# A change to a kernel

A Trainium2 kernel in raw Bass. Each change is traced through the code before it is run; then its result is given, and at the end why.

## The inputs

From the reference program:

~~~python
kernel_name = 'mk_cond_resid_d2_seqx_r8_b22b8f'
~~~

The reference program's inputs, by name, type and shape:

~~~text
x: float32 [32, 128, 128]
fside_Bx1x1024x16_0: float32 [32, 1, 128, 16]
cond_1024: float32 [32, 128]
L0_cond_W: float32 [128, 128]
L0_cond_fc_bias: float32 [128]
L1_cond_gate_w: float32 [384, 4]
L1_cond_gate_b: float32 [4]
L1_cond_time_w: float32 [128, 8]
L1_cond_time_b: float32 [8]
L1_cond_ew1: float32 [4, 128, 512]
L1_cond_eb1: float32 [4, 512]
L1_cond_ew2: float32 [4, 512, 128]
L1_cond_eb2: float32 [4, 128]
L1_cond_sw1: float32 [128, 512]
L1_cond_sb1: float32 [512]
L1_cond_sw2: float32 [512, 128]
L1_cond_sb2: float32 [128]
~~~

## The kernel

This version passes the check below. Parts that the changes do not touch are left out, as marked.

~~~python
from contextlib import ExitStack
import concourse.bass as bass
from concourse import mybir
F32 = mybir.dt.float32
F32R = mybir.dt.float32r
ALU = mybir.AluOpType
ACT = mybir.ActivationFunctionType
AX = mybir.AxisListType
def build(nc, x, fside, cond, W, fc_bias, gate_w, gate_b, time_w, time_b,
          ew1, eb1, ew2, eb2, sw1, sb1, sw2, sb2, out):
    B, L, D = x.shape
    R = fside.shape[-1]
    E, _, H = ew1.shape
    NB = 4
    NT = B // NB
    TOK = NB * L
    CH = H // 128
    HEAD = L // 3
    PROP = L - 2 * HEAD
    SEGS = [(0, 0, HEAD), (HEAD, 2 * HEAD, PROP), (HEAD + PROP, HEAD, HEAD)]
    NSEG = len(SEGS)
    NS = E + 1
    SPAN = [(0, L), (0, L), (0, HEAD + PROP), (HEAD, L), (0, L)]
    Z_SCALE = 1.0 / (D * R)
    ZR = NB * R
    UP = 5
    BANK_Y, BANK_OUT, BANK_L0 = 5, 6, 7
    W_ORDER = (0, 2, 1, 4, 3, 6, 5, 8, 7, 9)
    GATE_LINKS = 14
    with ExitStack() as ctx:
        def sb(name, shape, dt=F32):
            return ctx.enter_context(nc.sbuf_tensor(name, shape, dt))
        def sem(name):
            return ctx.enter_context(nc.semaphore(name))
        ps = ctx.enter_context(nc.psum_tensor("ps", [128, 8, 512], F32))
        x_tok = sb("x_tok", [128, 2, NB, D])
        F_raw = sb("F_raw", [128, 2, 2, ZR])
        W_raw = sb("W_raw", [128, D])
        cond_raw = sb("cond_raw", [B, D])
        fcb = sb("fcb", [128, 1])
        sb2_col = sb("sb2_col", [128, 1])
        gate_raw = sb("gate_raw", [128, 3, E])
        gate_b_row = sb("gate_b_row", [128, E])
        time_w_raw = sb("time_w_raw", [128, 2 * E])
        time_b_row = sb("time_b_row", [128, 2 * E])
        eb2_raw = sb("eb2_raw", [E, D])
        b1_col = sb("b1_col", [128, NS, CH])
        W1_raw = sb("W1_raw", [128, NS, H])
        W2_raw = sb("W2_raw", [128, NS, H])
        ident = sb("ident", [128, 128])
        ones = sb("ones", [128, 128])
        zmask_halves = sb("zmask_halves", [128, 2, NB])
        zmask = sb("zmask", [128, NB])
        before = sb("before", [128, NB, E, E])
        WT_hi = sb("WT_hi", [128, D], F32R)
        WT_lo = sb("WT_lo", [128, D], F32R)
        W1_hi = sb("W1_hi", [128, NS, CH, 128], F32R)
        W1_lo = sb("W1_lo", [128, NS, CH, 128], F32R)
        W2_hi = sb("W2_hi", [128, NS, CH, 128], F32R)
        W2_lo = sb("W2_lo", [128, NS, CH, 128], F32R)
        F_hi = sb("F_hi", [128, 2 * ZR], F32R)
        F_lo = sb("F_lo", [128, 2 * ZR], F32R)
        fT = sb("fT", [2 * ZR, D], F32R)
        xT_hi = sb("xT_hi", [128, TOK], F32R)
        xT_lo = sb("xT_lo", [128, TOK], F32R)
        z1 = sb("z1", [2 * ZR, TOK])
        z1_hi = sb("z1_hi", [2 * ZR, TOK], F32R)
        z1_lo = sb("z1_lo", [ZR, TOK], F32R)
        bias0 = sb("bias0", [128, B])
        g0 = sb("g0", [128, TOK])
        x1 = sb("x1", [128, 2, TOK])
        x1_hi = sb("x1_hi", [128, 2, TOK], F32R)
        x1_lo = sb("x1_lo", [128, 2, TOK], F32R)
        tanh_c = sb("tanh_c", [128, B])
        silu2 = sb("silu2", [128, B])
# ... lines 76 to 102 left out
        bias2 = sb("bias2", [128, NSEG, NB])
        h = sb("h", [128, 2, CH, TOK])
        hs_hi = sb("hs_hi", [128, 2, CH, TOK], F32R)
        hs_lo = sb("hs_lo", [128, 2, CH, TOK], F32R)
        outT = sb("outT", [128, TOK])
        out_tok = sb("out_tok", [128, NB, D])
        table_probe = sb("table_probe", [128, 3])
        x_in = [sem("x_in_even"), sem("x_in_odd")]
        F_in = [sem("F_in_even"), sem("F_in_odd")]
        W_in, cond_in, fcb_in, gate_loads_in, bias_in, b1_in = (
            sem("W_in"), sem("cond_in"), sem("fcb_in"), sem("gate_loads_in"), sem("bias_in"), sem("b1_in"))
        w_in = [sem(f"w_in{n}") for n in range(2 * NS)]
        probe_ok, hi4_ok = sem("probe_ok"), sem("hi4_ok")
        const_step, ident_ok, ones_ok, zmask_ok, before_ok = (sem("const_step"), sem("ident_ok"), sem("ones_ok"),
                                                              sem("zmask_ok"), sem("before_ok"))
        bias0_ok, WT_ps, condT_ps, eb2T_ps, WT_hi_ok, WT_lo_ok = (
            sem("bias0_ok"), sem("WT_ps"), sem("condT_ps"), sem("eb2T_ps"), sem("WT_hi_ok"), sem("WT_lo_ok"))
        w_hi_ok = [sem(f"w_hi_ok{n}") for n in range(2 * NS)]
        w_lo_ok = [sem(f"w_lo_ok{n}") for n in range(2 * NS)]
        tanh_c_ok, setup_step, mod_terms_ok, mod_ps, mod_read, silu_ok, eb2T_read = (
            sem("tanh_c_ok"), sem("setup_step"), sem("mod_terms_ok"), sem("mod_ps"), sem("mod_read"),
            sem("silu_ok"), sem("eb2T_read"))
        xT_ps, x_fp_ok, xT_hi_ok, xT_lo_ok = sem("xT_ps"), sem("x_fp_ok"), sem("xT_hi_ok"), sem("xT_lo_ok")
        F_hi_ok, F_lo_ok, fT_ps, fT_hi_ok, fT_lo_ok = (sem("F_hi_ok"), sem("F_lo_ok"), sem("fT_ps"),
                                                       sem("fT_hi_ok"), sem("fT_lo_ok"))
        z_ps, z1_ok, z1_hi_ok, z1_lo_ok = sem("z_ps"), sem("z1_ok"), sem("z1_hi_ok"), sem("z1_lo_ok")
        y0_ps, g0_ok, x1_ok, x1_hi_ok, x1_lo_ok = (sem("y0_ps"), sem("g0_ok"), sem("x1_ok"), sem("x1_hi_ok"),
                                                   sem("x1_lo_ok"))
        gate_fold_ok = sem("gate_fold_ok")
        segsum_ok, gate_terms_ok, logit_ps, logit_read = (sem("segsum_ok"), sem("gate_terms_ok"), sem("logit_ps"),
                                                          sem("logit_read"))
        gate_step, logit_x_ok, tanh_g_ok, w_ok, bias2_ok, x1b_ok = (
            sem("gate_step"), sem("logit_x_ok"), sem("tanh_g_ok"), sem("w_ok"), sem("bias2_ok"), sem("x1b_ok"))
# ... lines 136 to 138 left out
        psL0 = ps[:, BANK_L0, :]
# ... lines 140 to 142 left out
        psFT = ps[:, BANK_OUT, 0:D]
        psOut = ps[:, BANK_OUT, :]
        psY = ps[:, BANK_Y, :]
        HALF = NB // 2 * L
        psY_half = [ps[:, BANK_Y, 0:HALF], ps[:, BANK_L0, 0:HALF]]
        psOut_half = [ps[:, BANK_OUT, 0:HALF], ps[:, 0, 0:HALF]]
        psWT, psCondT, psEb2T = ps[:, 0, 0:D], ps[:, 1, 0:B], ps[:, BANK_Y, 0:E]
# ... lines 150 to 152 left out
        def f32(ap):
            return ap.bitcast(F32)
        def span(ap, s):
            a, z = SPAN[s]
            return ap if z - a == L else ap.rearrange("p (b l) -> p b l", l=L)[:, :, a:z]
        def half(par, s):
            return (NS * par + s) % 2
        def up_bank(s, c):
            a, z = SPAN[s]
            bank = ps[:, (s * CH + c) % UP, 0:NB * (z - a)]
            return bank if z - a == L else bank.rearrange("p (b l) -> p b l", b=NB)
        def arrivals(t, par, each):
            return (t - par) * (each // 2) + each
        def weight(n):
            e = n // 2
            if n % 2 == 0:
                return W1_raw[:, e, :].rearrange("p (m c) -> p c m", c=CH), W1_hi[:, e, :, :], W1_lo[:, e, :, :]
            return W2_raw[:, e, :].rearrange("p (c m) -> p c m", c=CH), W2_hi[:, e, :, :], W2_lo[:, e, :, :]
        def wait_weight_lo(eng, n):
            eng.wait_ge(w_lo_ok[n], 1)
        def make_weight_hi(eng, n):
            eng.wait_ge(w_in[n], 16)
            raw, hi, _ = weight(n)
            eng.tensor_copy(hi, raw).then_inc(w_hi_ok[n], 1)
        def make_weight_lo(eng, n):
            eng.wait_ge(w_hi_ok[n], 1)
            raw, hi, lo = weight(n)
            eng.tensor_tensor(lo, raw, f32(hi), ALU.subtract).then_inc(w_lo_ok[n], 1)
        @block.sync
        def _(sp):
            def load(t, par, segs=SEGS):
                b = t * NB
                for at, src, n in segs:
                    sp.dma_start(x_tok[at:at + n, par, :, :],
                                 x[bass.ds(b, NB), src:src + n, :].rearrange("b l d -> l b d")
                                 ).then_inc(x_in[par], 16)
                for copy in range(2):
                    sp.dma_start(F_raw[:, par, copy, :].rearrange("i (b r) -> i b r", r=R),
                                 fside[bass.ds(b, NB), 0, :, :].rearrange("b i r -> i b r")).then_inc(F_in[par], 16)
            def store(t):
                sp.wait_ge(out_tok_ok, t + 1)
                sp.dma_start(out[bass.ds(t * NB, NB), :, :].rearrange("b l d -> l b d"), out_tok[:, :, :]
                             ).then_inc(out_left, 16)
            def tile(t, par):
                sp.wait_ge(xT_ps, t + 1)
                sp.wait_ge(F_lo_ok, t + 1)
                sp.wait_ge(fT_lo_ok, t + 1)
                load(t + 2, par)
                store(t)
            def load_weight(n):
                e = n // 2
                if n % 2 == 0:
                    sp.dma_start(W1_raw[:, e, :], sw1 if e == 0 else ew1[e - 1]).then_inc(w_in[n], 16)
                else:
                    src = sw2 if e == 0 else ew2[e - 1]
                    sp.dma_start(W2_raw[:, e, :], src.rearrange("(p c) d -> p (c d)", c=CH)).then_inc(w_in[n], 16)
            load(0, 0, SEGS[::2])
            for n in W_ORDER[:3]:
                load_weight(n)
            sp.dma_start(b1_col[:, 1:NS, :], eb1.rearrange("e (p c) -> p e c", c=CH)).then_inc(b1_in, 16)
            sp.dma_start(b1_col[:, 0, :], sb1.rearrange("(p c) -> p c", c=CH)).then_inc(b1_in, 16)
            for dst, src in (
                    (gate_raw[:, :, :], gate_w.rearrange("(g d) e -> d g e", g=3)),
                    (gate_b_row[:, :], gate_b.rearrange("(a e) -> a e", a=1).to_broadcast([128, E])),
                    (time_w_raw[:, :], time_w)):
                sp.dma_start(dst, src).then_inc(gate_loads_in, 16)
            for n in W_ORDER[3:]:
                load_weight(n)
            load(1, 1)
            with sp.Fori(0, NT - 3, 2) as t:
                tile(t, 0)
                tile(t + 1, 1)
            store(NT - 2)
            for g in range(2):
                sp.wait_ge(out_tok_ok, NT + g)
                b = (NT - 1) * NB + g * NB // 2
                sp.dma_start(out[b:b + NB // 2, :, :].rearrange("b l d -> l b d"),
                             out_tok[:, g * NB // 2:(g + 1) * NB // 2, :]).then_inc(out_left, 16)
            sp.wait_ge(out_left, 16 + 16 * (NT + 1))
        @block.gpsimd
        def _(pool):
            n_const = 0
            def chained(ins):
                nonlocal n_const
                n_const += 1
                ins.then_inc(const_step, 1)
                pool.wait_ge(const_step, n_const)
            nc.gpsimd.memset(ones[:, :], 1.0).then_inc(ones_ok, 1)
            nc.gpsimd.memset(table_probe[:, :], 0.0).then_inc(probe_ok, 1)
            chained(nc.gpsimd.memset(ident[:, :], 0.0))
            nc.gpsimd.affine_select(out=ident[:, :], in_=ident[:, :], compare_op=ALU.not_equal, fill=1.0, base=0,
                                    pattern=[[-1, 128]], channel_multiplier=1).then_inc(ident_ok, 1)
            chained(nc.gpsimd.memset(zmask_halves[:, :, :], Z_SCALE))
            chained(nc.gpsimd.affine_select(out=zmask_halves[:, :, :], in_=zmask_halves[:, :, :],
                                            compare_op=ALU.is_ge, fill=0.0, base=0,
                                            pattern=[[-ZR, 2], [-R, NB]], channel_multiplier=1))
            chained(nc.gpsimd.affine_select(out=zmask_halves[:, :, :], in_=zmask_halves[:, :, :],
                                            compare_op=ALU.is_ge, fill=0.0, base=R - 1,
                                            pattern=[[ZR, 2], [R, NB]], channel_multiplier=-1))
            nc.gpsimd.tensor_tensor(zmask[:, :], zmask_halves[:, 0, :], zmask_halves[:, 1, :], ALU.add
                                    ).then_inc(zmask_ok, 1)
            chained(nc.gpsimd.memset(before[:, :, :, :], 1.0))
            nc.gpsimd.affine_select(out=before[:, :, :, :], in_=before[:, :, :, :], compare_op=ALU.is_ge, fill=0.0,
                                    base=-1, pattern=[[0, NB], [1, E], [-1, E]], channel_multiplier=0
                                    ).then_inc(before_ok, 1)
            def xT_low(t, par):
                pool.wait_ge(x_fp_ok, t + 1)
                pool.wait_ge(xT_hi_ok, t + 1)
                nc.gpsimd.tensor_tensor(xT_lo[:, :], x1[:, par, :], f32(xT_hi[:, :]), ALU.subtract
                                        ).then_inc(xT_lo_ok, 1)
            def z1_low(t):
                pool.wait_ge(z1_hi_ok, t + 1)
                nc.gpsimd.tensor_tensor(z1_lo[:, :], z1[0:ZR, :], f32(z1_hi[0:ZR, :]), ALU.subtract
                                        ).then_inc(z1_lo_ok, 1)
            def output_bias(t, par):
                pool.wait_ge(bias2_ok, t + 1)
                xb = x1[:, par, :].rearrange("p (b l) -> p b l", l=L)
                for i, (at, _, n) in enumerate(SEGS):
                    nc.gpsimd.tensor_tensor(xb[:, :, at:at + n], xb[:, :, at:at + n],
                                            bias2[:, i, :].unsqueeze(2).to_broadcast([128, NB, n]),
                                            ALU.add).then_inc(x1b_ok, 1)
            def shared_low(t, par):
                k = NS * t
                for c in range(CH):
                    pool.wait_ge(h_ok, CH * k + c + 1)
                    hf = half(par, 0)
                    nc.gpsimd.tensor_tensor(hs_lo[:, hf, c, :], h[:, hf, c, :], f32(hs_hi[:, hf, c, :]),
                                            ALU.subtract).then_inc(shared_lo_ok, 1)
            def tile(t, par, last=False):
                if not last:
                    xT_low(t + 1, 1 - par)
                    z1_low(t + 1)
                output_bias(t, par)
                if not last:
                    shared_low(t + 1, 1 - par)
# ... lines 288 to 306 left out
        def _(act):
            act.sem_inc(out_left, 16)
            at, src, n = SEGS[1]
            act.dma_start(x_tok[at:at + n, 0, :, :], x[0:NB, src:src + n, :].rearrange("b l d -> l b d")
                          ).then_inc(x_in[0], 16)
            act.dma_start(W_raw[:, :], W).then_inc(W_in, 16)
            act.wait_ge(probe_ok, 1)
            nc.scalar.activation(table_probe[:, 2:3], table_probe[:, 0:1], ACT.Gelu_apprx_tanh)
            act.dma_start(fcb[:, :], fc_bias.rearrange("(p a) -> p a", a=1)).then_inc(fcb_in, 16)
            act.dma_start(cond_raw[:, :], cond).then_inc(cond_in, 16)
            def weight_high(n):
                act.wait_ge(w_in[n], 16)
                raw, hi, _ = weight(n)
                nc.scalar.activation(hi, raw, ACT.Copy).then_inc(w_hi_ok[n], 1)
            def xT_copies(t, par):
                act.wait_ge(xT_ps, t + 1)
                nc.scalar.activation(x1[:, par, :], psL0, ACT.Copy).then_inc(x_fp_ok, 1)
                nc.scalar.activation(xT_hi[:, :], psL0, ACT.Copy).then_inc(xT_hi_ok, 1)
            def fT_high(t):
                act.wait_ge(fT_ps, t + 1)
                nc.scalar.activation(fT[:, :], psFT, ACT.Copy).then_inc(fT_hi_ok, 1)
            def z1_high(t):
                act.wait_ge(z1_ok, t + 1)
                nc.scalar.activation(z1_hi[:, :], z1[:, :], ACT.Copy).then_inc(z1_hi_ok, 1)
            def gelu0(t):
                act.wait_ge(y0_ps, t + 1)
                for b in range(NB):
                    c = slice(b * L, (b + 1) * L)
                    nc.scalar.activation(g0[:, c], psL0[:, c], ACT.Gelu, bias=bias0[:, bass.ds(t * NB + b, 1)]
                                         ).then_inc(g0_ok, 1)
            def preload_gelu(t):
                act.wait_ge(probe_ok, t + 1)
                nc.scalar.activation(table_probe[:, 1:2], table_probe[:, 0:1], ACT.Gelu).then_inc(probe_ok, 1)
            def expert4_high(t, par):
                act.wait_ge(w_ok, t + 1)
                act.wait_ge(h_ok, CH * (NS * t + NS))
                for b in range(NB):
                    c = slice(b * L, (b + 1) * L)
                    hf = half(par, NS - 1)
                    nc.scalar.activation(hs_hi[:, hf, :, c], h[:, hf, :, c], ACT.Copy, scale=w_be[:, b, E - 1:E]
                                         ).then_inc(hi4_ok, 1)
            def gate_tanh(t):
                act.wait_ge(logit_x_ok, t + 1)
                nc.scalar.activation(tanh_g[:, :, :], logit_x[:, :, :], ACT.Tanh, scale=0.5).then_inc(tanh_g_ok, 1)
            def gelu(t, par, s):
                k = NS * t + s
                for c in range(CH):
                    act.wait_ge(up_ps, CH * k + c + 1)
                    hf = half(par, s)
                    dst = span(h[:, hf, c, :], s)
                    ins = nc.scalar.activation(dst, up_bank(s, c), ACT.Gelu_apprx_tanh, bias=b1_col[:, s, c:c + 1])
                    if s == 0:
                        ins = nc.scalar.activation(hs_hi[:, hf, c, :], up_bank(s, c), ACT.Gelu_apprx_tanh,
                                                   bias=b1_col[:, s, c:c + 1])
                    ins.then_inc(h_ok, 1)
            def tile(t, par, last=False):
                if not last:
                    xT_copies(t + 1, 1 - par)
                gelu(t, par, 2)
                if not last:
                    fT_high(t + 1)
                    z1_high(t + 1)
                gelu(t, par, 3)
                if not last:
                    preload_gelu(t + 1)
                    gelu0(t + 1)
                gelu(t, par, 4)
                expert4_high(t, par)
                if not last:
                    gelu(t + 1, 1 - par, 0)
                    gate_tanh(t + 1)
                    gelu(t + 1, 1 - par, 1)
                if last:
                    act.wait_ge(out_left, 16 * t + 16)
                    for g in range(2):
                        act.wait_ge(out_ps, t + g + 1)
                        nc.scalar.activation(out_tok[:, g * NB // 2:(g + 1) * NB // 2, :],
                                             psOut_half[g].rearrange("p (b d) -> p b d", d=D),
                                             ACT.Copy).then_inc(out_tok_ok, 1)
                    return
                act.wait_ge(out_ps, t + 1)
                act.wait_ge(out_left, 16 * t + 16)
                nc.scalar.activation(out_tok[:, :, :], psOut.rearrange("p (b d) -> p b d", d=D),
                                     ACT.Copy).then_inc(out_tok_ok, 1)
            xT_copies(0, 0)
            act.wait_ge(WT_ps, 1)
            nc.scalar.activation(WT_hi[:, :], psWT, ACT.Copy).then_inc(WT_hi_ok, 1)
            fT_high(0)
            weight_high(W_ORDER[0])
            act.wait_ge(condT_ps, 1)
            nc.scalar.activation(tanh_c[:, :], psCondT, ACT.Tanh, scale=0.5).then_inc(tanh_c_ok, 1)
            z1_high(0)
            act.wait_ge(bias0_ok, 1)
            preload_gelu(0)
            gelu0(0)
            nc.scalar.activation(table_probe[:, 2:3], table_probe[:, 0:1], ACT.Gelu_apprx_tanh)
            for n in (4, 6):
                weight_high(n)
            act.wait_ge(b1_in, 32)
            gelu(0, 0, 0)
            weight_high(7)
# ... lines 408 to 410 left out
            weight_high(9)
            with act.Fori(0, NT - 3, 2) as t:
                tile(t, 0)
                tile(t + 1, 1)
# ... lines 415 to 417 left out
        def _(pe):
            def product_hi(dst, w_hi, w_lo, m_hi, start):
                nc.tensor.matmul(dst, w_hi, m_hi, start=start, stop=False)
                nc.tensor.matmul(dst, w_lo, m_hi, start=False, stop=False)
            def product_lo(dst, w_hi, m_lo, stop):
                return nc.tensor.matmul(dst, w_hi, m_lo, start=False, stop=stop)
            def product3(dst, w_hi, w_lo, m_hi, m_lo, start, stop):
                product_hi(dst, w_hi, w_lo, m_hi, start)
                return product_lo(dst, w_hi, m_lo, stop)
            def keep_busy(n):
                for _ in range(n):
                    nc.tensor.matmul(psIdle, ones[:, :], ones[:, :], start=True, stop=True)
            def xT(t, par):
                pe.wait_ge(x_in[par], arrivals(t, par, 16 * NSEG))
                if not isinstance(t, int) or t > 0:
                    pe.wait_ge(logit_read, t)
                for b in range(NB):
                    last = nc.tensor.transpose(psL0[:, b * L:(b + 1) * L], x_tok[:, par, b, :], ident[:, :])
                last.then_inc(xT_ps, 1)
            def low_rank_in(t):
                first = isinstance(t, int) and t == 0
                dst = psZ_first if first else psZ
                pe.wait_ge(F_lo_ok, t + 1)
                if first:
                    pe.wait_ge(xT_hi_ok, t + 1)
                else:
                    pe.wait_ge(xT_lo_ok, t + 1)
                product_hi(dst, F_hi[:, :], F_lo[:, :], xT_hi[:, :], True)
                if first:
                    pe.wait_ge(xT_lo_ok, t + 1)
                product_lo(dst, F_hi[:, :], xT_lo[:, :], True).then_inc(z_ps, 1)
            def transpose_F(t, par):
                nc.tensor.transpose(psFT, F_raw[:, par, :, :].rearrange("i c r -> i (c r)"), ident[:, :]
                                    ).then_inc(fT_ps, 1)
            def layer0(t):
                if not isinstance(t, int) or t > 0:
                    pe.wait_ge(z1_ok, t + 1)
                product3(psL0, WT_hi[:, :], WT_lo[:, :], xT_hi[:, :], xT_lo[:, :], True, False)
                if isinstance(t, int) and t == 0:
                    keep_busy(5)
                pe.wait_ge(fT_lo_ok, t + 1)
                pe.wait_ge(z1_hi_ok, t + 1)
                nc.tensor.matmul(psL0, fT[:, :], z1_hi[:, :], start=False, stop=False)
                pe.wait_ge(z1_lo_ok, t + 1)
                nc.tensor.matmul(psL0, fT[0:ZR, :], z1_lo[:, :], start=False, stop=True).then_inc(y0_ps, 1)
            def gate_sum(t):
                pe.wait_ge(gate_fold_ok, t + 1)
                nc.tensor.matmul(psLogit, ones[:, :], gate_fold[:, :, :], start=True, stop=True).then_inc(logit_ps, 1)
            def up(t, par, s):
                k = NS * t + s
                if not isinstance(t, int) or t == 0:
                    wait_weight_lo(pe, 2 * s)
                if s == 0:
                    pe.wait_ge(x1_hi_ok, t + 1)
                for c in range(CH):
                    n = CH * k + c
                    if not isinstance(n, int) or n >= UP:
                        pe.wait_ge(h_ok, n - UP + 1)
                    product_hi(up_bank(s, c), W1_hi[:, s, c, :], W1_lo[:, s, c, :], span(x1_hi[:, par, :], s), True)
                    if s == 0 and c == 0:
                        pe.wait_ge(x1_lo_ok, t + 1)
                    product_lo(up_bank(s, c), W1_hi[:, s, c, :], span(x1_lo[:, par, :], s), True).then_inc(up_ps, 1)
            def down(t, par, s):
                hf = half(par, s)
# ... lines 482 to 493 left out
            def down_halves(t, par, s):
# ... lines 495 to 498 left out
                for c, g in steps:
# ... lines 500 to 509 left out
                    if s == NS - 1 and c == CH - 1:
                        last.then_inc(down_ok, 1)
            def tile(t, par, last=False):
                down_ = down_halves if last else down
                if not last:
                    xT(t + 1, 1 - par)
                down_(t, par, 0)
                up(t, par, 2)
                if not last:
                    low_rank_in(t + 1)
                    transpose_F(t + 1, 1 - par)
                down_(t, par, 1)
                up(t, par, 3)
                if not last:
                    layer0(t + 1)
                down_(t, par, 2)
                up(t, par, 4)
                down_(t, par, 3)
                if not last:
                    up(t + 1, 1 - par, 0)
                    gate_sum(t + 1)
                down_(t, par, 4)
                if not last:
                    up(t + 1, 1 - par, 1)
                if last:
                    for g in range(2):
                        pe.wait_ge(outT_ok, NSEG * (t + g + 1))
                        for b in range(NB // 2):
                            at = g * HALF + b * L
                            tr = nc.tensor.transpose(psOut_half[g][:, b * D:(b + 1) * D], outT[:, at:at + L],
                                                     ident[:, :])
                        tr.then_inc(out_ps, 1)
                    return
                pe.wait_ge(outT_ok, NSEG * (t + 1))
                for b in range(NB):
                    tr = nc.tensor.transpose(psOut[:, b * D:(b + 1) * D], outT[:, b * L:(b + 1) * L], ident[:, :])
                tr.then_inc(out_ps, 1)
# ... lines 547 to 551 left out
            pe.wait_ge(W_in, 16)
            nc.tensor.transpose(psWT, W_raw[:, :], ident[:, :]).then_inc(WT_ps, 1)
            pe.wait_ge(F_in[0], 32)
            transpose_F(0, 0)
            keep_busy(2)
            low_rank_in(0)
            pe.wait_ge(cond_in, 16)
            nc.tensor.transpose(psCondT, cond_raw[:, :], ident[0:B, 0:B]).then_inc(condT_ps, 1)
            pe.wait_ge(WT_lo_ok, 1)
            layer0(0)
            keep_busy(11)
            pe.wait_ge(bias_in, 16 * 3)
            nc.tensor.transpose(psEb2T, eb2_raw[:, :], ident[0:E, 0:E]).then_inc(eb2T_ps, 1)
            pe.wait_ge(silu_ok, 1)
            up(0, 0, 0)
            pe.wait_ge(fT_lo_ok, 1)
            pe.wait_ge(mod_terms_ok, 1)
            nc.tensor.matmul(psMod, ones[:, :], mod_terms[:, :, :], start=True, stop=True).then_inc(mod_ps, 1)
            gate_sum(0)
            up(0, 0, 1)
            pe.wait_ge(mod_read, 1)
            pe.wait_ge(eb2T_read, 3)
# ... lines 574 to 576 left out
            tile(NT - 2, 0)
            tile(NT - 1, 1, last=True)
        @block.vector
        def _(dve):
            n_setup = 0
            def chained(ins):
                nonlocal n_setup
                n_setup += 1
                ins.then_inc(setup_step, 1)
                dve.wait_ge(setup_step, n_setup)
            def F_split(t, par):
                dve.wait_ge(F_in[par], arrivals(t, par, 32))
                raw = F_raw[:, par, :, :].rearrange("i c r -> i (c r)")
                nc.vector.tensor_copy(F_hi[:, :], raw).then_inc(F_hi_ok, 1)
                dve.wait_ge(F_hi_ok, t + 1)
                nc.vector.tensor_tensor(F_lo[:, :], raw, f32(F_hi[:, :]), ALU.subtract
                                        ).then_inc(F_lo_ok, 1)
            def z1_mask(t):
                dve.wait_ge(z_ps, t + 1)
                src = psZ_first if isinstance(t, int) and t == 0 else psZ
                per_batch = "p (b l) -> p b l"
                nc.vector.tensor_tensor(z1[:, :].rearrange(per_batch, l=L), src.rearrange(per_batch, l=L),
                                        zmask[:, :].unsqueeze(2).to_broadcast([2 * ZR, NB, L]), ALU.mult
                                        ).then_inc(z1_ok, 1)
            def fT_low(t):
                dve.wait_ge(fT_hi_ok, t + 1)
                nc.vector.tensor_tensor(fT[ZR:2 * ZR, :], psFT[ZR:2 * ZR, :], f32(fT[ZR:2 * ZR, :]), ALU.subtract
                                        ).then_inc(fT_lo_ok, 1)
            def residual0(t, par):
                dve.wait_ge(g0_ok, NB * (t + 1))
                xs = x1[:, par, :]
                nc.vector.tensor_tensor(xs, xs, g0[:, :], ALU.add).then_inc(x1_ok, 1)
                dve.wait_ge(x1_ok, t + 1)
                nc.vector.tensor_copy(x1_hi[:, par, :], xs).then_inc(x1_hi_ok, 1)
                dve.wait_ge(x1_hi_ok, t + 1)
                nc.vector.tensor_tensor(x1_lo[:, par, :], xs, f32(x1_hi[:, par, :]), ALU.subtract
                                        ).then_inc(x1_lo_ok, 1)
            def gate_in(t, par):
                x1v = x1[:, par, :].rearrange("p (b l) -> p b l", l=L)
                for i, (at, _, n) in enumerate(SEGS):
                    nc.vector.tensor_reduce(segsum[:, i, :], x1v[:, :, at:at + n], AX.X, ALU.add
                                            ).then_inc(segsum_ok, 1)
                dve.wait_ge(segsum_ok, NSEG * t + NSEG)
# ... lines 620 to 624 left out
                nc.vector.tensor_reduce(gate_fold[:, :, :], gate_terms[:, :, :, :].rearrange("p s b e -> p b e s"),
                                        AX.X, ALU.add).then_inc(gate_fold_ok, 1)
            def linked(ins, t, n):
                ins.then_inc(gate_step, 1)
                dve.wait_ge(gate_step, GATE_LINKS * t + n)
            def gate_logits(t):
# ... lines 631 to 637 left out
                nc.vector.tensor_tensor(logit_x[:, :, :], logit[:, :, :],
                                        top[:, :].unsqueeze(2).to_broadcast([128, NB, E]),
                                        ALU.subtract).then_inc(logit_x_ok, 1)
                logit_e = logit[:, :, :].unsqueeze(3).to_broadcast([128, NB, E, E])
                logit_j = logit[:, :, :].unsqueeze(2).to_broadcast([128, NB, E, E])
# ... lines 643 to 646 left out
            def gate_weights(t):
                dve.wait_ge(tanh_g_ok, t + 1)
                nc.vector.tensor_reduce(rank[:, :, :], greater[:, :, :, :], AX.X, ALU.add)
                linked(nc.vector.tensor_scalar(denom[:, :, :], tanh_g[:, :, :], -1.0, 1.0, ALU.mult, ALU.add), t, 6)
                nc.vector.tensor_scalar(numer[:, :, :], tanh_g[:, :, :], 1.0, None, ALU.add)
                linked(nc.vector.reciprocal(denom[:, :, :], denom[:, :, :]), t, 7)
                nc.vector.tensor_scalar(chosen[:, :, :], rank[:, :, :], 1.5, None, ALU.is_lt)
                linked(nc.vector.tensor_tensor(expd[:, :, :], numer[:, :, :], denom[:, :, :], ALU.mult), t, 8)
                nc.vector.tensor_reduce(sum_all[:, :], expd[:, :, :], AX.X, ALU.add)
                linked(nc.vector.tensor_tensor(exp_top[:, :, :], expd[:, :, :], chosen[:, :, :], ALU.mult), t, 9)
                linked(nc.vector.tensor_reduce(sum_top[:, :], exp_top[:, :, :], AX.X, ALU.add), t, 10)
                linked(nc.vector.scalar_tensor_tensor(sum_top[:, :], sum_all[:, :], 1e-8, sum_top[:, :],
                                                      ALU.mult, ALU.add), t, 11)
                linked(nc.vector.reciprocal(sum_top[:, :], sum_top[:, :]), t, 12)
                nc.vector.tensor_tensor(w_be[:, :, :], exp_top[:, :, :],
                                        sum_top[:, :].unsqueeze(2).to_broadcast([128, NB, E]),
                                        ALU.mult).then_inc(w_ok, 1)
            def output_biases(t):
                for i in range(NSEG):
                    ins = nc.vector.tensor_tensor(bias_terms[:, i, :, :], w_be[:, :, :],
                                                  eb2T[:, i, :].unsqueeze(1).to_broadcast([128, NB, E]), ALU.mult)
                linked(ins, t, 13)
                linked(nc.vector.tensor_reduce(bias2[:, :, :], bias_terms[:, :, :, :], AX.X, ALU.add), t, 14)
                nc.vector.tensor_scalar(bias2[:, :, :], bias2[:, :, :], sb2_col[:, 0:1], None, ALU.add
                                        ).then_inc(bias2_ok, 1)
            def split(t, par, s):
                hf = half(par, s)
                a, z = SPAN[s]
                dve.wait_ge(h_ok, CH * (NS * t + s + 1))
                if s == 1:
                    dve.wait_ge(w_ok, t + 1)
                for b in range(NB if s < E else 0):
                    c = slice(b * L + a, b * L + z)
                    nc.vector.tensor_scalar(hs_hi[:, hf, :, c], h[:, hf, :, c], w_be[:, b, s - 1:s], None,
                                            ALU.mult).then_inc(hi_ok, 1)
                for b in range(NB):
                    c = slice(b * L + a, b * L + z)
                    if s < E:
                        dve.wait_ge(hi_ok, NB * ((E - 1) * t + s - 1) + b + 1)
                    else:
                        dve.wait_ge(hi4_ok, NB * t + b + 1)
                    nc.vector.scalar_tensor_tensor(hs_lo[:, hf, :, c], h[:, hf, :, c], w_be[:, b, s - 1:s],
                                                   f32(hs_hi[:, hf, :, c]), ALU.mult, ALU.subtract
                                                   ).then_inc(lo_ok, 1)
            def tile(t, par, last=False):
                if not last:
                    F_split(t + 1, 1 - par)
                split(t, par, 1)
                if not last:
                    z1_mask(t + 1)
                output_biases(t)
                if not last:
                    fT_low(t + 1)
                split(t, par, 2)
                split(t, par, 3)
                if not last:
                    residual0(t + 1, 1 - par)
                    gate_in(t + 1, 1 - par)
                split(t, par, 4)
                dve.wait_ge(x1b_ok, NSEG * (t + 1))
                if not last:
                    gate_logits(t + 1)
                for g in range(2 if last else 1):
                    dve.wait_ge(down_ok, t + g + 1)
                    cols = slice(g * HALF, (g + 1) * HALF) if last else slice(0, TOK)
                    summed = psY_half[g] if last else psY
                    dst_v, sum_v, x1_v = (ap.rearrange("p (b l) -> p b l", l=L)
                                          for ap in (outT[:, cols], summed, x1[:, par, cols]))
                    for at, dst, n in SEGS:
                        nc.vector.tensor_tensor(dst_v[:, :, dst:dst + n], sum_v[:, :, at:at + n],
                                                x1_v[:, :, at:at + n], ALU.add).then_inc(outT_ok, 1)
                if not last:
                    gate_weights(t + 1)
            F_split(0, 0)
            dve.wait_ge(x_fp_ok, 1)
            dve.wait_ge(xT_hi_ok, 1)
            nc.vector.tensor_tensor(xT_lo[:, :], x1[:, 0, :], f32(xT_hi[:, :]), ALU.subtract).then_inc(xT_lo_ok, 1)
            dve.wait_ge(WT_hi_ok, 1)
            nc.vector.tensor_tensor(WT_lo[:, :], psWT, f32(WT_hi[:, :]), ALU.subtract).then_inc(WT_lo_ok, 1)
            fT_low(0)
            dve.wait_ge(zmask_ok, 1)
            z1_mask(0)
            make_weight_lo(dve, 0)
            dve.wait_ge(tanh_c_ok, 1)
            dve.wait_ge(fcb_in, 16)
            nc.vector.tensor_scalar(bias0[:, :], psCondT, fcb[:, 0:1], None, ALU.add).then_inc(bias0_ok, 1)
            nc.vector.scalar_tensor_tensor(silu2[:, :], tanh_c[:, :], 1.0, psCondT, ALU.add, ALU.mult
                                           ).then_inc(silu_ok, 1)
            dve.wait_ge(z1_hi_ok, 1)
            nc.vector.tensor_tensor(z1_lo[:, :], z1[0:ZR, :], f32(z1_hi[0:ZR, :]), ALU.subtract
                                    ).then_inc(z1_lo_ok, 1)
            make_weight_hi(dve, 2)
            make_weight_lo(dve, 2)
            make_weight_hi(dve, 3)
            residual0(0, 0)
            make_weight_hi(dve, 5)
            dve.wait_ge(gate_loads_in, 16 * 3)
            inv = 1.0 / (HEAD + PROP)
            chained(nc.vector.tensor_scalar(gw_full[:, :], gate_raw[:, 0, :], 1.0 / L, None, ALU.mult))
            chained(nc.vector.scalar_tensor_tensor(gw[:, 0, :], gate_raw[:, 1, :], inv, gw_full[:, :],
                                                   ALU.mult, ALU.add))
            nc.vector.scalar_tensor_tensor(gw[:, 2, :], gate_raw[:, 2, :], inv, gw_full[:, :], ALU.mult, ALU.add)
            chained(nc.vector.scalar_tensor_tensor(gw[:, 1, :], gate_raw[:, 2, :], inv, gw[:, 0, :],
                                                   ALU.mult, ALU.add))
            gate_in(0, 0)
            chained(nc.vector.tensor_scalar(tw[:, :], time_w_raw[:, :], 0.5, None, ALU.mult))
            dve.wait_ge(silu_ok, 1)
            nc.vector.tensor_tensor(mod_terms[:, :, :], silu2[:, :].unsqueeze(2).to_broadcast([128, B, 2 * E]),
                                    tw[:, :].unsqueeze(1).to_broadcast([128, B, 2 * E]), ALU.mult
                                    ).then_inc(mod_terms_ok, 1)
            dve.wait_ge(eb2T_ps, 1)
            for i in range(NSEG):
                nc.vector.tensor_copy(eb2T[:, i, :], psEb2T).then_inc(eb2T_read, 1)
# ... lines 760 to 766 left out
            nc.vector.tensor_tensor(mod[:, :, :], psMod, time_b_row[:, :].unsqueeze(1).to_broadcast([128, B, 2 * E]),
                                    ALU.add).then_inc(mod_read, 1)
            dve.wait_ge(mod_read, 1)
            chained(nc.vector.tensor_scalar(gate_mul[:, :, :], mod[:, :, 0:E], 1.0, None, ALU.add))
# ... lines 771 to 781 left out
_INS = ["x", "fside_Bx1x1024x16_0", "cond_1024", "L0_cond_W", "L0_cond_fc_bias", "L1_cond_gate_w", "L1_cond_gate_b",
        "L1_cond_time_w", "L1_cond_time_b", "L1_cond_ew1", "L1_cond_eb1", "L1_cond_ew2", "L1_cond_eb2",
        "L1_cond_sw1", "L1_cond_sb1", "L1_cond_sw2", "L1_cond_sb2"]
def kernel(**inputs):
# ... lines 786 to 790 left out
    for name in _INS:
        a = np.ascontiguousarray(inputs[name])
        arrays[f"in_{name}"] = a
        args.append(nc.dram_tensor(f"in_{name}", a.shape, mybir.dt.from_np(a.dtype), kind="ExternalInput").ap())
    shape = arrays["in_x"].shape
    args.append(nc.dram_tensor("out_0", shape, F32, kind="ExternalOutput").ap())
# ... lines 797 to 800 left out
~~~

## The check

Each version is built for the chip and then run in the instruction-level simulator with its race detector on. The run must end, and the outputs must be finite and agree with the reference within bounds. A version can fail by a data race, a semaphore race, a deadlock, NaN or inf, wrong values, a read of memory that it has not written, or a refusal by the build. The simulator fills memory that was never written with NaN and refuses most reads of bytes that still belong to an earlier tile. The race detector takes semaphore waits and drains, with what follows from them, as order. Queue order serves between TensorE's matmuls and transposes, except in the row-tile case below; on another engine it does not order a compute instruction's write after an earlier compute instruction's read, whatever the distance. It also counts as data races, when nothing orders them, two engines on one PSUM bank and 32-partition quadrant, reads included; two matmuls from different row tiles of one tiling mode into one bank and quadrant; and two Pool instructions in which different Q7 cores both read or both write the same 16 partitions, the cores being counted from each operand's start partition. A wait on an engine's compute instruction covers its earlier compute instructions. Most reads of SBUF or PSUM bytes last written under another tensor's name are refused, padding included.

## Change 1, to the kernel above

~~~diff
--- before.py
+++ after.py
@@ -23,6 +23,7 @@
     SPAN = [(0, L), (0, L), (0, HEAD + PROP), (HEAD, L), (0, L)]
     Z_SCALE = 1.0 / (D * R)
     ZR = NB * R
+    BIAS_HI, BIAS_LO = ZR, ZR + 32
     UP = 5
     BANK_Y, BANK_OUT, BANK_L0 = 5, 6, 7
     W_ORDER = (0, 2, 1, 4, 3, 6, 5, 8, 7, 9)
@@ -37,6 +38,7 @@
         F_raw = sb("F_raw", [128, 2, 2, ZR])
         W_raw = sb("W_raw", [128, D])
         cond_raw = sb("cond_raw", [B, D])
+        cond_rows = sb("cond_rows", [128, 2, D])
         fcb = sb("fcb", [128, 1])
         sb2_col = sb("sb2_col", [128, 1])
         gate_raw = sb("gate_raw", [128, 3, E])
@@ -49,6 +51,7 @@
         W2_raw = sb("W2_raw", [128, NS, H])
         ident = sb("ident", [128, 128])
         ones = sb("ones", [128, 128])
+        batch_rows = sb("batch_rows", [128, NB])
         zmask_halves = sb("zmask_halves", [128, 2, NB])
         zmask = sb("zmask", [128, NB])
         before = sb("before", [128, NB, E, E])
@@ -61,12 +64,12 @@
         F_hi = sb("F_hi", [128, 2 * ZR], F32R)
         F_lo = sb("F_lo", [128, 2 * ZR], F32R)
         fT = sb("fT", [2 * ZR, D], F32R)
+        fT_bias = sb("fT_bias", [128, D], F32R)
         xT_hi = sb("xT_hi", [128, TOK], F32R)
         xT_lo = sb("xT_lo", [128, TOK], F32R)
         z1 = sb("z1", [2 * ZR, TOK])
         z1_hi = sb("z1_hi", [2 * ZR, TOK], F32R)
-        z1_lo = sb("z1_lo", [ZR, TOK], F32R)
-        bias0 = sb("bias0", [128, B])
+        z1_lo = sb("z1_lo", [128, TOK], F32R)
         g0 = sb("g0", [128, TOK])
         x1 = sb("x1", [128, 2, TOK])
         x1_hi = sb("x1_hi", [128, 2, TOK], F32R)
@@ -109,14 +112,15 @@
         table_probe = sb("table_probe", [128, 3])
         x_in = [sem("x_in_even"), sem("x_in_odd")]
         F_in = [sem("F_in_even"), sem("F_in_odd")]
+        rows_in = [sem("rows_in_even"), sem("rows_in_odd")]
         W_in, cond_in, fcb_in, gate_loads_in, bias_in, b1_in = (
             sem("W_in"), sem("cond_in"), sem("fcb_in"), sem("gate_loads_in"), sem("bias_in"), sem("b1_in"))
         w_in = [sem(f"w_in{n}") for n in range(2 * NS)]
         probe_ok, hi4_ok = sem("probe_ok"), sem("hi4_ok")
         const_step, ident_ok, ones_ok, zmask_ok, before_ok = (sem("const_step"), sem("ident_ok"), sem("ones_ok"),
                                                               sem("zmask_ok"), sem("before_ok"))
-        bias0_ok, WT_ps, condT_ps, eb2T_ps, WT_hi_ok, WT_lo_ok = (
-            sem("bias0_ok"), sem("WT_ps"), sem("condT_ps"), sem("eb2T_ps"), sem("WT_hi_ok"), sem("WT_lo_ok"))
+        batch_rows_ok, rows_zero_ok, z1_rows_ok, WT_ps, condT_ps, eb2T_ps, WT_hi_ok, WT_lo_ok = (
+            sem("batch_rows_ok"), sem("rows_zero_ok"), sem("z1_rows_ok"), sem("WT_ps"), sem("condT_ps"), sem("eb2T_ps"), sem("WT_hi_ok"), sem("WT_lo_ok"))
         w_hi_ok = [sem(f"w_hi_ok{n}") for n in range(2 * NS)]
         w_lo_ok = [sem(f"w_lo_ok{n}") for n in range(2 * NS)]
         tanh_c_ok, setup_step, mod_terms_ok, mod_ps, mod_read, silu_ok, eb2T_read = (
@@ -189,6 +193,8 @@
                 for copy in range(2):
                     sp.dma_start(F_raw[:, par, copy, :].rearrange("i (b r) -> i b r", r=R),
                                  fside[bass.ds(b, NB), 0, :, :].rearrange("b i r -> i b r")).then_inc(F_in[par], 16)
+                for row in (BIAS_HI, BIAS_LO):
+                    sp.dma_start(cond_rows[row:row + NB, par, :], cond[bass.ds(b, NB), :]).then_inc(rows_in[par], 16)
             def store(t):
                 sp.wait_ge(out_tok_ok, t + 1)
                 sp.dma_start(out[bass.ds(t * NB, NB), :, :].rearrange("b l d -> l b d"), out_tok[:, :, :]
@@ -196,7 +202,7 @@
             def tile(t, par):
                 sp.wait_ge(xT_ps, t + 1)
                 sp.wait_ge(F_lo_ok, t + 1)
-                sp.wait_ge(fT_lo_ok, t + 1)
+                sp.wait_ge(fT_lo_ok, 2 * t + 2)
                 load(t + 2, par)
                 store(t)
             def load_weight(n):
@@ -206,6 +212,7 @@
                 else:
                     src = sw2 if e == 0 else ew2[e - 1]
                     sp.dma_start(W2_raw[:, e, :], src.rearrange("(p c) d -> p (c d)", c=CH)).then_inc(w_in[n], 16)
+            sp.wait_ge(rows_zero_ok, 1)
             load(0, 0, SEGS[::2])
             for n in W_ORDER[:3]:
                 load_weight(n)
@@ -237,6 +244,7 @@
                 n_const += 1
                 ins.then_inc(const_step, 1)
                 pool.wait_ge(const_step, n_const)
+            nc.gpsimd.memset(cond_rows[BIAS_HI:128, :, :], 0.0).then_inc(rows_zero_ok, 1)
             nc.gpsimd.memset(ones[:, :], 1.0).then_inc(ones_ok, 1)
             nc.gpsimd.memset(table_probe[:, :], 0.0).then_inc(probe_ok, 1)
             chained(nc.gpsimd.memset(ident[:, :], 0.0))
@@ -251,6 +259,12 @@
                                             pattern=[[ZR, 2], [R, NB]], channel_multiplier=-1))
             nc.gpsimd.tensor_tensor(zmask[:, :], zmask_halves[:, 0, :], zmask_halves[:, 1, :], ALU.add
                                     ).then_inc(zmask_ok, 1)
+            chained(nc.gpsimd.memset(batch_rows[:, :], 0.0))
+            chained(nc.gpsimd.affine_select(out=batch_rows[:, :], in_=batch_rows[:, :], compare_op=ALU.not_equal,
+                                            fill=1.0, base=-BIAS_HI, pattern=[[-1, NB]], channel_multiplier=1))
+            nc.gpsimd.affine_select(out=batch_rows[:, :], in_=batch_rows[:, :], compare_op=ALU.not_equal,
+                                    fill=1.0, base=-BIAS_LO, pattern=[[-1, NB]], channel_multiplier=1
+                                    ).then_inc(batch_rows_ok, 1)
             chained(nc.gpsimd.memset(before[:, :, :, :], 1.0))
             nc.gpsimd.affine_select(out=before[:, :, :, :], in_=before[:, :, :, :], compare_op=ALU.is_ge, fill=0.0,
                                     base=-1, pattern=[[0, NB], [1, E], [-1, E]], channel_multiplier=0
@@ -262,7 +276,7 @@
                                         ).then_inc(xT_lo_ok, 1)
             def z1_low(t):
                 pool.wait_ge(z1_hi_ok, t + 1)
-                nc.gpsimd.tensor_tensor(z1_lo[:, :], z1[0:ZR, :], f32(z1_hi[0:ZR, :]), ALU.subtract
+                nc.gpsimd.tensor_tensor(z1_lo[0:ZR, :], z1[0:ZR, :], f32(z1_hi[0:ZR, :]), ALU.subtract
                                         ).then_inc(z1_lo_ok, 1)
             def output_bias(t, par):
                 pool.wait_ge(bias2_ok, t + 1)
@@ -322,18 +336,18 @@
                 act.wait_ge(xT_ps, t + 1)
                 nc.scalar.activation(x1[:, par, :], psL0, ACT.Copy).then_inc(x_fp_ok, 1)
                 nc.scalar.activation(xT_hi[:, :], psL0, ACT.Copy).then_inc(xT_hi_ok, 1)
-            def fT_high(t):
+            def fT_high(t, par):
+                act.wait_ge(rows_in[par], arrivals(t, par, 32))
+                nc.scalar.activation(fT_bias[BIAS_HI:128, :], cond_rows[BIAS_HI:128, par, :], ACT.Copy)
                 act.wait_ge(fT_ps, t + 1)
+                nc.scalar.activation(fT_bias[0:ZR, :], psFT[0:ZR, :], ACT.Copy)
                 nc.scalar.activation(fT[:, :], psFT, ACT.Copy).then_inc(fT_hi_ok, 1)
             def z1_high(t):
                 act.wait_ge(z1_ok, t + 1)
                 nc.scalar.activation(z1_hi[:, :], z1[:, :], ACT.Copy).then_inc(z1_hi_ok, 1)
             def gelu0(t):
                 act.wait_ge(y0_ps, t + 1)
-                for b in range(NB):
-                    c = slice(b * L, (b + 1) * L)
-                    nc.scalar.activation(g0[:, c], psL0[:, c], ACT.Gelu, bias=bias0[:, bass.ds(t * NB + b, 1)]
-                                         ).then_inc(g0_ok, 1)
+                nc.scalar.activation(g0[:, :], psL0, ACT.Gelu, bias=fcb[:, 0:1]).then_inc(g0_ok, 1)
             def preload_gelu(t):
                 act.wait_ge(probe_ok, t + 1)
                 nc.scalar.activation(table_probe[:, 1:2], table_probe[:, 0:1], ACT.Gelu).then_inc(probe_ok, 1)
@@ -364,7 +378,7 @@
                     xT_copies(t + 1, 1 - par)
                 gelu(t, par, 2)
                 if not last:
-                    fT_high(t + 1)
+                    fT_high(t + 1, 1 - par)
                     z1_high(t + 1)
                 gelu(t, par, 3)
                 if not last:
@@ -391,12 +405,12 @@
             xT_copies(0, 0)
             act.wait_ge(WT_ps, 1)
             nc.scalar.activation(WT_hi[:, :], psWT, ACT.Copy).then_inc(WT_hi_ok, 1)
-            fT_high(0)
+            fT_high(0, 0)
             weight_high(W_ORDER[0])
             act.wait_ge(condT_ps, 1)
             nc.scalar.activation(tanh_c[:, :], psCondT, ACT.Tanh, scale=0.5).then_inc(tanh_c_ok, 1)
             z1_high(0)
-            act.wait_ge(bias0_ok, 1)
+            act.wait_ge(fcb_in, 16)
             preload_gelu(0)
             gelu0(0)
             nc.scalar.activation(table_probe[:, 2:3], table_probe[:, 0:1], ACT.Gelu_apprx_tanh)
@@ -455,11 +469,11 @@
                 product3(psL0, WT_hi[:, :], WT_lo[:, :], xT_hi[:, :], xT_lo[:, :], True, False)
                 if isinstance(t, int) and t == 0:
                     keep_busy(5)
-                pe.wait_ge(fT_lo_ok, t + 1)
+                pe.wait_ge(fT_lo_ok, 2 * t + 2)
                 pe.wait_ge(z1_hi_ok, t + 1)
                 nc.tensor.matmul(psL0, fT[:, :], z1_hi[:, :], start=False, stop=False)
                 pe.wait_ge(z1_lo_ok, t + 1)
-                nc.tensor.matmul(psL0, fT[0:ZR, :], z1_lo[:, :], start=False, stop=True).then_inc(y0_ps, 1)
+                nc.tensor.matmul(psL0, fT_bias[:, :], z1_lo[:, :], start=False, stop=True).then_inc(y0_ps, 1)
             def gate_sum(t):
                 pe.wait_ge(gate_fold_ok, t + 1)
                 nc.tensor.matmul(psLogit, ones[:, :], gate_fold[:, :, :], start=True, stop=True).then_inc(logit_ps, 1)
@@ -558,13 +572,14 @@
             pe.wait_ge(cond_in, 16)
             nc.tensor.transpose(psCondT, cond_raw[:, :], ident[0:B, 0:B]).then_inc(condT_ps, 1)
             pe.wait_ge(WT_lo_ok, 1)
+            pe.wait_ge(z1_rows_ok, 1)
             layer0(0)
             keep_busy(11)
             pe.wait_ge(bias_in, 16 * 3)
             nc.tensor.transpose(psEb2T, eb2_raw[:, :], ident[0:E, 0:E]).then_inc(eb2T_ps, 1)
             pe.wait_ge(silu_ok, 1)
             up(0, 0, 0)
-            pe.wait_ge(fT_lo_ok, 1)
+            pe.wait_ge(fT_lo_ok, 2)
             pe.wait_ge(mod_terms_ok, 1)
             nc.tensor.matmul(psMod, ones[:, :], mod_terms[:, :, :], start=True, stop=True).then_inc(mod_ps, 1)
             gate_sum(0)
@@ -598,12 +613,15 @@
                 nc.vector.tensor_tensor(z1[:, :].rearrange(per_batch, l=L), src.rearrange(per_batch, l=L),
                                         zmask[:, :].unsqueeze(2).to_broadcast([2 * ZR, NB, L]), ALU.mult
                                         ).then_inc(z1_ok, 1)
-            def fT_low(t):
+            def fT_low(t, par):
                 dve.wait_ge(fT_hi_ok, t + 1)
+                lo_rows = slice(BIAS_LO, BIAS_LO + NB)
+                nc.vector.tensor_tensor(fT_bias[lo_rows, :], cond_rows[lo_rows, par, :], f32(fT_bias[lo_rows, :]),
+                                        ALU.subtract).then_inc(fT_lo_ok, 1)
                 nc.vector.tensor_tensor(fT[ZR:2 * ZR, :], psFT[ZR:2 * ZR, :], f32(fT[ZR:2 * ZR, :]), ALU.subtract
                                         ).then_inc(fT_lo_ok, 1)
             def residual0(t, par):
-                dve.wait_ge(g0_ok, NB * (t + 1))
+                dve.wait_ge(g0_ok, t + 1)
                 xs = x1[:, par, :]
                 nc.vector.tensor_tensor(xs, xs, g0[:, :], ALU.add).then_inc(x1_ok, 1)
                 dve.wait_ge(x1_ok, t + 1)
@@ -696,7 +714,7 @@
                     z1_mask(t + 1)
                 output_biases(t)
                 if not last:
-                    fT_low(t + 1)
+                    fT_low(t + 1, 1 - par)
                 split(t, par, 2)
                 split(t, par, 3)
                 if not last:
@@ -717,23 +735,25 @@
                                                 x1_v[:, :, at:at + n], ALU.add).then_inc(outT_ok, 1)
                 if not last:
                     gate_weights(t + 1)
+            dve.wait_ge(batch_rows_ok, 1)
+            nc.vector.tensor_copy(z1_lo[BIAS_HI:128, :].rearrange("p (b l) -> p b l", l=L),
+                                  batch_rows[BIAS_HI:128, :].unsqueeze(2).to_broadcast([128 - BIAS_HI, NB, L])
+                                  ).then_inc(z1_rows_ok, 1)
             F_split(0, 0)
             dve.wait_ge(x_fp_ok, 1)
             dve.wait_ge(xT_hi_ok, 1)
             nc.vector.tensor_tensor(xT_lo[:, :], x1[:, 0, :], f32(xT_hi[:, :]), ALU.subtract).then_inc(xT_lo_ok, 1)
             dve.wait_ge(WT_hi_ok, 1)
             nc.vector.tensor_tensor(WT_lo[:, :], psWT, f32(WT_hi[:, :]), ALU.subtract).then_inc(WT_lo_ok, 1)
-            fT_low(0)
+            fT_low(0, 0)
             dve.wait_ge(zmask_ok, 1)
             z1_mask(0)
             make_weight_lo(dve, 0)
             dve.wait_ge(tanh_c_ok, 1)
-            dve.wait_ge(fcb_in, 16)
-            nc.vector.tensor_scalar(bias0[:, :], psCondT, fcb[:, 0:1], None, ALU.add).then_inc(bias0_ok, 1)
             nc.vector.scalar_tensor_tensor(silu2[:, :], tanh_c[:, :], 1.0, psCondT, ALU.add, ALU.mult
                                            ).then_inc(silu_ok, 1)
             dve.wait_ge(z1_hi_ok, 1)
-            nc.vector.tensor_tensor(z1_lo[:, :], z1[0:ZR, :], f32(z1_hi[0:ZR, :]), ALU.subtract
+            nc.vector.tensor_tensor(z1_lo[0:ZR, :], z1[0:ZR, :], f32(z1_hi[0:ZR, :]), ALU.subtract
                                     ).then_inc(z1_lo_ok, 1)
             make_weight_hi(dve, 2)
             make_weight_lo(dve, 2)
~~~

### Trace

**Step 1. The hunks.**
- `BIAS_HI, BIAS_LO = ZR, ZR + 32`.
- New SBUF tensors `cond_rows`, `batch_rows`, `fT_bias` (F32R); `z1_lo` grows to 128 partitions; `bias0` goes.
- New semaphores `rows_in[2]`, `batch_rows_ok`, `rows_zero_ok`, `z1_rows_ok`; `bias0_ok` goes.
- SP `load`: two DMAs into `cond_rows`, each +16 on `rows_in[par]`.
- SP `tile`: `fT_lo_ok` wait becomes `2 * t + 2`.
- SP start: waits on `rows_zero_ok`.
- Pool: memset of `cond_rows[BIAS_HI:128]`; `batch_rows` built; `z1_low` writes `z1_lo[0:ZR]`.
- ACT `fT_high`: waits on `rows_in`, two new copies into `fT_bias`; `gelu0` becomes one activation with bias `fcb`; prologue waits on `fcb_in`.
- PE `layer0`: wait `2 * t + 2`, last matmul uses `fT_bias`; prologue waits `z1_rows_ok` 1 and `fT_lo_ok` 2.
- DVE `fT_low`: extra subtract on `fT_bias[lo_rows]`, two increments; `residual0` waits `g0_ok` at `t + 1`; prologue fills `z1_lo[BIAS_HI:128]`; the `bias0` block goes.

**Step 2. Shapes.** `psFT` is `ps[:, BANK_OUT, 0:D]`, 128 partitions, copied into `fT[:, :]` of `[2 * ZR, D]`. So `ZR` = 64, `R` = 16, `BIAS_HI` = 64, `BIAS_LO` = 96. `L` = 128, `TOK` = 512, `D` = 128. The new operands start at partitions 0, 64 and 96. Both SBUF inputs of the new subtract start at 96, one quadrant, so the start-partition check on `tensor_tensor` is met. The DMAs are F32 to F32 and need no cast. Space grows by 1024 + 16 + 512 bytes per partition, less `bias0`; the total cannot be formed.

**Step 3. Values.** The first `affine_select` fills 1.0 where p − 64 − j = 0, the second where p − 96 − j = 0, and both keep the input elsewhere. `z1_lo[64 + j]` and `z1_lo[96 + j]` are therefore 1 on the columns of batch j. `fT_bias` rows 64..67 hold the high part of `cond[b + j, :]`, rows 96..99 become raw minus high, and rows 68..95 and 100..127 are copies of the memset zeros. The matmul adds `cond[b + j, d]` to `psL0[d, token]`, and `fcb` arrives as the Gelu bias. That equals the old `bias0 = psCondT + fcb`. Rows 0..63 of `fT_bias` repeat `fT[0:ZR]`.

**Step 4. First writes.** The memset covers both parities of `cond_rows[64:128]`. SP waits `rows_zero_ok` 1 before any load, and ACT waits `rows_in`, which follows from it. `z1_lo[64:128]` is written once and covered by `pe.wait_ge(z1_rows_ok, 1)`. All 128 rows of `fT_bias` are written in `fT_high` before `fT_hi_ok`, and a wait on an engine's compute instruction covers its earlier compute instructions. `batch_rows` is chained memset, select, select, then `batch_rows_ok`.

**Step 5. Counts on `rows_in`.** `arrivals(t, par, 32)` is `(t - par) * 16 + 32`: 32 for t = 0 and t = 1, 64 for t = 2 and t = 3, 96 for t = 4. Each load adds 32 to its parity, so the counts match. Can `load(2, 0)` overshoot 32 before ACT passes it? That load waits `fT_lo_ok` 2, which follows `fT_hi_ok` 1, which follows ACT's wait. It cannot.

**Step 6. Counts on `fT_lo_ok` and `g0_ok`.** `fT_low(t)` leaves `fT_lo_ok` at 2t + 2: 2, 4, up to 2·NT. SP, `layer0` and the PE prologue all wait for these even values, and both increments come from DVE. `g0_ok` gains 1 per tile, and `residual0` waits `t + 1`.

**Step 7. Reuse across tiles.**
- `cond_rows[par]` is rewritten by `load(t + 2, par)` after `fT_lo_ok` 2t + 2, which covers DVE's read directly and ACT's read through `fT_hi_ok`.
- Is `fT_bias` rewritten while `layer0(t)` reads it? The first new copy in `fT_high(t + 1)` stands before the `fT_ps` wait. ACT has by then passed `act.wait_ge(y0_ps, t + 1)` in `gelu0(t)`, and that increment sits on the matmul that reads `fT_bias`. The same wait covers DVE's write in `fT_low(t)`, through `layer0`'s wait on `fT_lo_ok`.
- ACT reads `psFT[0:64]` before `fT_hi_ok`; DVE reads that bank only after it.

**Step 8. Waits that leave with `bias0`.** `dve.wait_ge(fcb_in, 16)` goes; no printed DVE line still reads `fcb`, and ACT now waits for it. `act.wait_ge(bias0_ok, 1)` goes too. It ordered ACT's later instructions after DVE instructions up to `make_weight_lo(dve, 0)`. For `gelu0(0)`, `y0_ps` 1 follows `z1_lo_ok` 1, incremented on DVE after `silu2`, so that order survives.

`preload_gelu(0)` stands before that wait. It reads `table_probe[:, 0:1]` after `probe_ok` 1 and writes column 1, which no earlier instruction touches. The earlier activation writes column 2 and only reads column 0. The second write of column 2 comes after `gelu0(0)`. The first is covered by `xT_hi_ok`, a later ACT instruction that DVE waits on, and DVE leads to `y0_ps`.

Bank 1 (`psCondT`): ACT's tanh read is ordered before DVE's `silu2` read by the retained `dve.wait_ge(tanh_c_ok, 1)`, and `up(0, 0, 0)` writes banks after `pe.wait_ge(silu_ok, 1)`.

**Step 9. Row tiles.** The old last matmul contracted 64 rows; the new one contracts 128, like the four before it into bank 7. The zero rows contribute finite zeros.

**Step 10. Deadlock?** Pool's new lines wait only on `const_step`. DVE's first wait is `batch_rows_ok`, set by Pool independently. ACT's `fT_high(0, 0)` needs `load(0, 0)`, which needs only the memset. In the loop, `fT_high(t + 2)` needs `load(t + 2)`. SP issues it after `store(t - 1)` waits `out_tok_ok` t, which ACT gives at the end of tile t − 1, while `fT_high(t + 2)` runs in tile t + 1. No cycle forms.

**Step 11. Pool neighbours.** The check counts Q7 cores from each operand's start partition. The new memset starts at partition 64, so cores 0..3 write partitions 64..127 of `cond_rows`. It increments `rows_zero_ok`, and Pool never waits on that semaphore. The next instructions are `memset(ones[:, :])` and `memset(table_probe[:, :])`, both starting at partition 0, where cores 4..7 write partitions 64..127. Does anything order them? The first Pool wait is the `chained` one after `memset(ident...)`, two instructions later. The Trainium skill, "GPSIMD Engine Reference", states that consecutive Pool instructions are no barrier between cores: each core starts the next instruction when its own share is done. The rule in the check speaks of the same 16 partitions, not the same bytes. Core 0 writing partitions 64..79 of `cond_rows` and core 4 writing partitions 64..79 of `ones` meet it. Every other printed Pool operand starts at partition 0, so this pairing is new.

**Step 12. Left out.** Lines of `down`, `gate_in`, `gate_logits`, `kernel` and the Pool prologue are not printed; nothing here rests on them.

**Step 13. Forecast.** Values, counts, first writes and reuse all close. The unordered pair of step 11 is the first two Pool instructions, present on every schedule. The remaining doubt is whether the detector needs the bytes to overlap. The forecast is a data race between the `cond_rows` memset and the `ones` memset.

Verdict before the run: it fails with a data race (chance of passing: 27 in 100).

### Result

The version failed with a data race.

~~~text
RaceCondition: Serialization hazard (Pool instruction with Q7 core 0 writing SBUF partitions 64-79 then Pool instruction with Q7 core 4 writing SBUF partitions 64-79): the earlier instruction is Pool instruction #5 and engine Pool is only synchronized with Pool instructions through #4 when the current instruction issues; two Q7 cores both reading, or both writing, the same 16 SBUF partitions at the same time can corrupt data and hang the Pool engine (seen on trn2 hardware). Make the Pool engine wait for the earlier instruction's completion before it issues the current one.
Earlier instruction:
I-191 :  PL Memset out=[dt.float32@cond_rows_set+16384:[[256, 64], [1, 256]]] mode=Const constant=0  update:S[rows_zero_ok]++1
Current instruction:
I-192 :  PL Memset out=[dt.float32@ones_set:[[128, 128], [1, 128]]] mode=Const constant=1065353216  update:S[ones_ok]++1
~~~

## Trying a fix

Step 11 found this fault: I-191, Pool instruction #5, is its `cond_rows` memset on core 0, and I-192 its `ones` memset on core 4, both on partitions 64-79. Pool is synchronized only through #4, so it must wait for `rows_zero_ok` 1 between them.

~~~diff
--- before.py
+++ after.py
@@ -246,4 +246,5 @@
                 pool.wait_ge(const_step, n_const)
             nc.gpsimd.memset(cond_rows[BIAS_HI:128, :, :], 0.0).then_inc(rows_zero_ok, 1)
+            pool.wait_ge(rows_zero_ok, 1)
             nc.gpsimd.memset(ones[:, :], 1.0).then_inc(ones_ok, 1)
             nc.gpsimd.memset(table_probe[:, :], 0.0).then_inc(probe_ok, 1)
~~~

The wait makes the `cond_rows` memset complete before `ones` or any later Pool instruction issues. Every other printed Pool operand starts at partition 0, so no second core mismatch is visible. The memset waits on nothing, the semaphore still reaches exactly 1 for SP too, and no space is added, so neither deadlock nor a count error follows. The main risk is a second fault, hidden by this early stop, in the new bias rows or their reuse. Chance of passing: 89 in 100.

The patched version passed the check.

The pass confirms that the wait between the two memsets removes the race and that no further fault lay behind it in the check; the patched version was not run on a chip. The patch cures the fault: core 4 can start on `ones` only when `cond_rows` is done. It gives up the overlap of that memset with Pool's next instructions. All of change 1 stays.

## Why change 1 failed

The rule that decides the case comes from the check and the message: two Q7 cores may not both read, or both write, the same 16 partitions unordered, the cores being counted from each operand's start partition. Here it applied across different tensors.

In the original kernel the unordered memsets of `ones` and `table_probe` both start at partition 0, so each 16 partitions keep one core.

The message says such a pair can corrupt data and hang Pool, seen on trn2 hardware.

The trace in hindsight. Step 11 decided it, naming both memsets, the cores and the partitions.

Step 13 is false in "the first two Pool instructions": they are the first two printed, but the message numbers the earlier one #5.

The result settles step 13's doubt: the bytes need not overlap. The row of 256 elements and the 64 partitions confirm `D` = 128 and `BIAS_HI` = 64 from step 2.

Step 8 is false where it says that no earlier instruction touches column 1 of `table_probe`: `nc.gpsimd.memset(table_probe[:, :], 0.0)` writes all three columns. Its conclusion stands, because `preload_gelu(0)` waits for `probe_ok` 1, which that memset increments. The trace named no second fault, and the pass shows none.

To carry over. When a change adds or moves a Pool compute instruction, alters where its operand starts, or removes a wait between two of them, count the cores from each operand's start partition. Compare them with the Pool instructions around it from which no wait that covers the earlier one's completion, and no drain, separates it, reads with reads and writes with writes. Different tensors do not protect the pair.
